# Re-spaced schedule of the per-block stages (own product, weighing, squares, degree sums) across all engines, and a reordered final weighing

A Trainium2 kernel in raw Bass, reviewed for correctness before it was run.

## The reference

~~~python
import numpy as np
import jax
import jax.numpy as jnp
def _softmax(x, axis=-1):
    return jax.nn.softmax(x, axis=axis)
def _gelu(x):
    return jax.nn.gelu(x, approximate=True)
def _silu(x):
    return jax.nn.silu(x)
def _sigmoid(x):
    return jax.nn.sigmoid(x)
def _layernorm(x, axis=-1, eps=1e-05):
    m = jnp.mean(x, axis=axis, keepdims=True)
    v = jnp.var(x, axis=axis, keepdims=True)
    return (x - m) / jnp.sqrt(v + eps)
def _scatter_add(tgt, idx, src, axis=0):
    return tgt.at[idx].add(src)
def _segment_sum(src, seg, n):
    return jax.ops.segment_sum(src, seg, n)
kernel_name = 'mk_adj_preln_d1_adj_r2_568cc6'
def setup_inputs(seed: int=0):
    np.random.seed(seed)
    _w = jnp.asarray
    def _rec_inputs():
        import jax
        import jax.numpy as jnp
        _gk = jax.random.key(seed)
        x = 7.22e-05 + 1 * jax.random.normal(jax.random.fold_in(_gk, 1), (4096, 256), jnp.float32)
        _a = jax.random.bernoulli(jax.random.fold_in(_gk, 2), 0.000488281, (4096, 4096))
        _a = jnp.logical_or(_a, jnp.eye(4096, dtype=bool))
        _af = _a.astype(jnp.float32)
        _af = _af * jax.random.uniform(jax.random.fold_in(_gk, 3), (4096, 4096), jnp.float32, 0.05, 1)
        adj = _af
        return (x, adj)
    x, adj = _rec_inputs()
    def _L0_gnn_setup():
        import jax, jax.numpy as jnp
        import numpy as np
        N = 8192
        F_IN = 256
        F_OUT = 256
        key = jax.random.key(seed)
        k = jax.random.split(key, 6)
        h = jax.random.normal(k[0], (N, F_IN), dtype=jnp.float32)
        adj = jax.random.uniform(k[1], (N, N), dtype=jnp.float32)
        W_neigh = jax.random.normal(k[2], (F_OUT, F_IN), dtype=jnp.float32) * (1.0 / np.sqrt(F_IN))
        b_neigh = jax.random.normal(k[3], (F_OUT,), dtype=jnp.float32) * 0.01
        W_self = jax.random.normal(k[4], (F_OUT, F_IN), dtype=jnp.float32) * (1.0 / np.sqrt(F_IN))
        b_self = jax.random.normal(k[5], (F_OUT,), dtype=jnp.float32) * 0.01
        return {'h': h, 'adj': adj, 'W_neigh': W_neigh, 'b_neigh': b_neigh, 'W_self': W_self, 'b_self': b_self}
    _L0_gnn_all = _L0_gnn_setup()
    _L0_gnn_in = {k: v for k, v in _L0_gnn_all.items() if k in ('W_neigh', 'b_neigh', 'W_self', 'b_self')}
    del _L0_gnn_all
    return {'x': x, 'adj': adj, 'L0_gnn_W_neigh': _L0_gnn_in['W_neigh'], 'L0_gnn_b_neigh': _L0_gnn_in['b_neigh'], 'L0_gnn_W_self': _L0_gnn_in['W_self'], 'L0_gnn_b_self': _L0_gnn_in['b_self']}
def reference(x, adj, L0_gnn_W_neigh, L0_gnn_b_neigh, L0_gnn_W_self, L0_gnn_b_self):
    import jax
    import jax.numpy as jnp
    def _L0_gnn_ref(h, adj, W_neigh, b_neigh, W_self, b_self):
        import jax, jax.numpy as jnp
        import numpy as np
        N = 8192
        F_IN = 256
        F_OUT = 256
        deg = jnp.sum(adj, axis=1, keepdims=True) + 1e-05
        adj_norm = adj / deg
        h_neigh = adj_norm @ h
        out = h_neigh @ W_neigh.T + b_neigh + h @ W_self.T + b_self
        return jax.nn.relu(out)
    h = jnp.maximum(_layernorm(x, axis=-1), 0.0)
    x = x + _L0_gnn_ref(h, adj, L0_gnn_W_neigh, L0_gnn_b_neigh, L0_gnn_W_self, L0_gnn_b_self)
    return x
_drawn_inputs = setup_inputs
def setup_inputs(seed=0):
    import zlib
    import numpy as np
    out = dict(_drawn_inputs(seed))
    spreads = {}
    factors = {'L0_gnn_b_neigh': 8.0, 'L0_gnn_b_self': 8.0}
    for name, (base, spread) in spreads.items():
        noise = np.random.default_rng([zlib.crc32(name.encode()), seed]).standard_normal(out[name].shape)
        drawn = base * np.exp(spread * noise) if base else spread * noise
        out[name] = jnp.asarray(drawn.astype(out[name].dtype))
    for name, factor in factors.items():
        out[name] = (out[name] * factor).astype(out[name].dtype)
    return out
~~~

## The kernel before

This version passed the check below.

~~~python
from contextlib import ExitStack
import concourse.bass as bass
from concourse import mybir
P = 128
ALU = mybir.AluOpType
ACT = mybir.ActivationFunctionType
AX = mybir.AxisListType
F32 = mybir.dt.float32
F32R = mybir.dt.float32r
LN_EPS = 1e-5
DEG_EPS = 1e-5
RAW = 6
RING = 4
UJ = 2
UI = 4
WARM = 9
def gnn_layer(nc, x, adj, wn, ws, bn, bs, out):
    _, T, F = x.shape
    Q, U, _, _, _ = adj.shape
    KC = F // P
    R = UI * P
    S = Q * U
    assert U * UJ == T and Q * UI == T and F == 2 * P and Q % 2 == 0 and Q == 8 and U == 16
    order = [(s % 2, s // 2) for s in range(2 * U - 4)] + [(q, u) for q in range(2) for u in range(U - 2, U)]
    order += [(s // U, s % U) for s in range(2 * U, S)]
    last_unit = [max(s for s in range(S) if order[s][0] == q) for q in range(Q)]
    PAIRS = T // 2
    by_dma = [(0, 0), (0, 1), (0, 3), (0, 5), (0, 7), (1, 0), (0, 9), (0, 11)] + [(1, u) for u in (1, 2, 4, 6, 8, 10)]
    dma_from = [5, 8, 11, 15, 18, 20, 22, 25, 27, 29, 31, 34, 37, 40]
    pre = {q: [(q, u) for u in range(4)] for q in range(4, Q)}
    pre_from = [(16 * (q - 1) + d, q, n) for q in pre for n, d in enumerate((2, 6, 10, 13))]
    by_vector = [order[s] not in by_dma and order[s] not in pre.get(order[s][0], []) for s in range(S)]
    vector_added = [sum(by_vector[:s + 1]) for s in range(S)]
    first_added = [min(s for s in range(S) if order[s][0] == q and by_vector[s]) for q in range(Q)]
    own_at = [40, 56, 68, 79, 89, 98, 108, 123]
    weigh_at = [44, 60, 72, 83, 93, 102, 114, 130]
    square_at = [30, 48] + [o - 10 for o in own_at[2:]]
    moves = [2, 3] + [2] * (Q - 2)
    degrees_at = [w + 1 for w in weigh_at[:-1]]
    product_at = [31, 46, 62, 74, 85] + [last_unit[q] + 3 for q in range(5, Q)]
    fold_at = [30, 33] + [last_unit[q] + 1 for q in range(2, Q - 1)]
    halves_at = [(32, 35), (47, 48)]
    flip_at = [37, 51, 55, 66] + [last_unit[q] + 2 for q in range(4, Q - 1)]
    runs_at = [38, 52, 65, 77, 88] + [last_unit[q] + 4 for q in range(5, Q - 1)]
    norm_at = [0, 0, 1, 2] + [2 * p - 5 for p in range(4, PAIRS)]
    make_at = [0, 2, 3] + [2 * p - 2 for p in range(3, PAIRS - 1)] + [2 * PAIRS - 5]
    split_at = [0, 2, 3] + [2 * p - 1 for p in range(3, PAIRS - 1)] + [2 * PAIRS - 4]
    with ExitStack() as ctx:
        def sb(name, shape, dt=F32):
            return ctx.enter_context(nc.sbuf_tensor(name, shape, dt))
        def sem(name):
            return ctx.enter_context(nc.semaphore(name))
        x_sb = sb("x_sb", [P, T, F])
        h_hi = sb("h_hi", [P, T, F], F32R)
        h_lo = sb("h_lo", [P, T, F], F32R)
        adj_raw = sb("adj_raw", [P, RAW, UJ, R])
        adj_hi = sb("adj_hi", [P, RING, UJ, R], F32R)
        adj_lo = sb("adj_lo", [P, RING, UJ, R], F32R)
        shared = sb("shared", [P, 4, UI * F])
        h_row = shared[:, 0, :].rearrange("p (r a f) -> p r a f", r=2, a=2)
        own = shared[:, 1, :].rearrange("p (t f) -> p t f", t=UI)
        total_dma = shared[:, 2:4, :].rearrange("p q (a r) -> p q a r", a=UJ)
        w_hi = sb("w_hi", [P, KC, 2, F], F32R)
        w_lo = sb("w_lo", [P, KC, 2, F], F32R)
        p_hi = sb("p_hi", [P, KC, R], F32R)
        p_lo = sb("p_lo", [P, KC, R], F32R)
        ht = sb("ht", [P, 2, UI, KC, P], F32R)
        total = sb("total", [P, 2, UJ, R])
        sums = sb("sums", [P, 2, R])
        fold = sb("fold", [P, P])
        in_quarter = sb("in_quarter", [P, UI, 4])
        part = sb("part", [P, R // 32])
        picked = sb("picked", [P, UI, 4])
        b_sum = sb("b_sum", [P, 1, F])
        stats = sb("stats", [P, T, 6])
        mv = sb("mv", [P, T, 2])
        rstd = sb("rstd", [P, T])
        shift = sb("shift", [P, T])
        consts = sb("consts", [P, 3, 2])
        deg = sb("deg", [P, 3, UI])
        w_raw = own[:, :, :].rearrange("p (k w) f -> p k w f", w=2)
        b_raw = sums[:, 0, :].rearrange("p (b f) -> p b f", b=2)
        banks = ctx.enter_context(nc.psum_tensor("banks", [P, 8, 512], F32))
        s_x = [sem(f"x_pair_loaded{n}") for n in range(PAIRS)]
        s_x1 = sem("x_second_tile_loaded")
        s_w = sem("w_loaded")
        s_b = sem("b_loaded")
        s_raw = [sem(f"adj_raw_loaded{r}") for r in range(RAW)]
        s_h0 = sem("first_tiles_of_h_ready")
        s_warm = sem("warm_zeroed")
        s_var = sem("first_tiles_variances")
        s_first = sem("first_tiles_offsets")
        s_fold = sem("fold_step_done")
        s_quarter = sem("in_quarter_ready")
        s_flipped = sem("sums_flipped")
        s_part = sem("part_sums_ready")
        s_consts = sem("consts_ready")
        s_whi = sem("w_hi_ready")
        s_wlo = sem("w_lo_ready")
        s_bsum = sem("b_sum_ready")
        s_stats = sem("stats_done")
        s_mv = sem("mv_done")
        s_rstd = sem("rstd_step_done")
        s_minus = sem("minus_means_ready")
        s_norm = sem("norm_ready")
        s_h = sem("h_pair_ready")
        s_hhi = sem("h_hi_ready")
        s_hlo = sem("h_lo_ready")
        s_hi = sem("adj_hi_ready")
        s_lo = sem("adj_lo_ready")
        s_add = sem("unit_added")
        s_dadd = [sem(f"unit_added_by_dma{q}") for q in range(2)]
        s_pre = [sem(f"first_units_added_by_dma{b}") for b in range(2)]
        s_used = sem("adj_unit_used")
        s_half = sem("first_feature_half_complete")
        s_phi = sem("p_hi_ready")
        s_plo = sem("p_lo_ready")
        s_square = sem("h_squares_turned")
        s_ht = sem("h_turned")
        s_own = sem("own_product_done")
        s_owned = sem("own_product_taken")
        s_ownb = sem("own_with_bias")
        s_folded = sem("total_folded")
        s_both = sem("dma_half_joined")
        s_sums = sem("degree_sums_joined")
        s_summed = sem("degrees_summed")
        s_deg = sem("degree_step_done")
        s_rdeg = sem("rdeg_ready")
        s_weighed = sem("weighed")
        s_joined = sem("rows_joined")
        s_relu = sem("relu_ready")
        s_final = sem("rows_final")
        s_last = sem("last_rows_joined")
        s_tail = [sem(f"last_rows_final{b}") for b in range(UI)]
        s_out = sem("out_stored")
        MAIN = [[0, 1], [2, 3]]
        SMALL = [4, 5]
        SUMMED = 7
        TAIL = [4, 5, 0, 1]
        block = ctx.enter_context(nc.Block())
        @block.sync
        def _(sp):
            def load_x(p):
                sp.dma_start(x_sb[:, 2 * p:2 * p + 2, :], x[:, 2 * p:2 * p + 2, :]).then_inc(s_x[p], 16)
            def load_unit(s):
                q, u = order[s]
                if s >= RAW:
                    old = s - RAW
                    if old == 0:
                        sp.wait_ge(s_used, 1)
                    else:
                        sp.wait_ge(s_hi, old)
                        sp.wait_ge(s_lo, old)
                    if by_vector[old]:
                        sp.wait_ge(s_add, vector_added[old])
                sp.dma_start(adj_raw[:, s % RAW, :, :], adj[q, u, :, :, :]).then_inc(s_raw[s % RAW], 16)
            def store_rows(q):
                rows = slice(q * UI, (q + 1) * UI)
                sp.wait_ge(s_final, q + 1)
                sp.dma_start(out[:, rows, :], x_sb[:, rows, :]).then_inc(s_out, 16)
            sp.dma_start(x_sb[:, 0, :], x[:, 0, :]).then_inc(s_x[0], 16)
            for s in range(S):
                load_unit(s)
                if s in (2, 3, 4):
                    load_x(s)
                if s >= 7 and s % 2 == 1 and (s + 3) // 2 < PAIRS:
                    load_x((s + 3) // 2)
                if s == 9:
                    sp.dma_start(w_raw[:, :, 0, :], wn).then_inc(s_w, 16)
                if s == 11:
                    sp.dma_start(w_raw[:, :, 1, :], ws).then_inc(s_w, 16)
                if s == 13:
                    sp.dma_start(b_raw[:, 0, :], bn.broadcast_to([P, F])).then_inc(s_b, 16)
                    sp.dma_start(b_raw[:, 1, :], bs.broadcast_to([P, F])).then_inc(s_b, 16)
                for q in range(Q - 1):
                    if s == weigh_at[q] + 12:
                        store_rows(q)
            for b in (0, 1, 3):
                row = slice((Q - 1) * UI + b, (Q - 1) * UI + b + 1)
                sp.wait_ge(s_tail[b], 1)
                sp.dma_start(out[:, row, :], x_sb[:, row, :]).then_inc(s_out, 16)
            sp.wait_ge(s_out, 16 * (Q - 1 + UI))
        @block.gpsimd
        def _(pool):
            def norm(p):
                cols = slice(2 * p, 2 * p + 2)
                pool.wait_ge(s_mv, p + 2)
                nc.gpsimd.tensor_tensor(rstd[:, cols], mv[:, cols, 1], consts[:, 0, :], ALU.add).then_inc(s_rstd, 1)
                pool.wait_ge(s_rstd, 2 * p)
                nc.gpsimd.tensor_tensor(rstd[:, cols], rstd[:, cols], consts[:, 1, :], ALU.pow).then_inc(s_rstd, 1)
                nc.gpsimd.tensor_tensor(shift[:, cols], mv[:, cols, 0], consts[:, 2, :], ALU.mult).then_inc(s_minus, 1)
                pool.wait_ge(s_rstd, 2 * p + 1)
                pool.wait_ge(s_minus, p - 1)
                nc.gpsimd.tensor_tensor(shift[:, cols], shift[:, cols], rstd[:, cols], ALU.mult).then_inc(s_norm, 1)
            def add_unit(n):
                q, u = by_dma[n]
                prior = sum(by_dma[m][0] == q for m in range(n))
                pool.wait_ge(s_used, dma_from[n])
                if prior >= 1:
                    pool.wait_ge(s_dadd[q], 16 * prior)
                    pool.dma_start(total_dma[:, q, :, :], adj[q, u, :, :, :], accum_op=ALU.add).then_inc(s_dadd[q], 16)
                else:
                    pool.dma_start(total_dma[:, q, :, :], adj[q, u, :, :, :]).then_inc(s_dadd[q], 16)
            def add_ahead(at, q, n):
                pool.wait_ge(s_used, at)
                if n == 0:
                    pool.wait_ge(s_folded, q - 1)
                    pool.dma_start(total[:, q % 2, :, :], adj[q, n, :, :, :]).then_inc(s_pre[q % 2], 16)
                else:
                    pool.wait_ge(s_pre[q % 2], 64 * (q // 2 - 2) + 16 * n)
                    pool.dma_start(total[:, q % 2, :, :], adj[q, n, :, :, :], accum_op=ALU.add).then_inc(s_pre[q % 2], 16)
            def make_fold(part):
                if part == 0:
                    nc.gpsimd.memset(fold[:, :], 0.0).then_inc(s_fold, 1)
                for n in range(4 * part, 4 + 3 * part):
                    pool.wait_ge(s_fold, n + 1)
                    nc.gpsimd.affine_select(out=fold[:, :], in_=fold[:, :], compare_op=ALU.not_equal, fill=1.0,
                                            base=32 * n - 96, pattern=[[-1, P]], channel_multiplier=1).then_inc(s_fold, 1)
            def add_bias(q):
                pool.wait_ge(s_owned, q + 1)
                if q == 0:
                    pool.wait_ge(s_bsum, 1)
                nc.gpsimd.tensor_tensor(own[:, :, :], own[:, :, :], b_sum[:, :, :].broadcast_to([P, UI, F]), ALU.add) \
                  .then_inc(s_ownb, 1)
            def add_x(q):
                rows = slice(q * UI, (q + 1) * UI)
                pool.wait_ge(s_relu, q + 1)
                nc.gpsimd.tensor_tensor(x_sb[:, rows, :], x_sb[:, rows, :], own[:, :, :], ALU.add).then_inc(s_final, 1)
            for n, value in enumerate((LN_EPS, -0.5, -1.0)):
                nc.gpsimd.memset(consts[:, n, :], value).then_inc(s_consts, 1)
            make_fold(0)
            pool.wait_ge(s_consts, 3)
            for n, cols in enumerate((slice(0, 1), slice(1, 2), slice(2, 4))):
                pool.wait_ge(s_var, n + 1)
                nc.gpsimd.tensor_tensor(rstd[:, cols], rstd[:, cols], consts[:, 1, 0:cols.stop - cols.start], ALU.pow) \
                  .then_inc(s_rstd, 1)
                if n == 0:
                    make_fold(1)
            for s in range(S):
                for p in range(2, PAIRS):
                    if s == norm_at[p]:
                        norm(p)
                for n in range(len(by_dma)):
                    if s == dma_from[n] + 3:
                        add_unit(n)
                for at, q, n in pre_from:
                    if s == at + 2:
                        add_ahead(at, q, n)
                for q in range(Q):
                    if s == own_at[q] + 5 and q < Q - 1:
                        add_bias(q)
                    if s == weigh_at[q] + 7 and q < Q - 1:
                        add_x(q)
            add_bias(Q - 1)
            row = (Q - 1) * UI
            pool.wait_ge(s_relu, Q)
            nc.gpsimd.tensor_tensor(x_sb[:, row, :], x_sb[:, row, :], own[:, 0, :], ALU.add).then_inc(s_tail[0], 1)
        @block.scalar
        def _(act):
            def split_unit(s):
                act.wait_ge(s_raw[s % RAW], 16 * (s // RAW + 1))
                if s >= RING:
                    act.wait_ge(s_used, s - RING + 1)
                nc.scalar.activation(adj_hi[:, s % RING, :, :], adj_raw[:, s % RAW, :, :], ACT.Copy).then_inc(s_hi, 1)
            def normalise(t, slot):
                return nc.scalar.activation(slot, x_sb[:, t, :], ACT.Relu, bias=shift[:, t:t + 1], scale=rstd[:, t:t + 1])
            def make_h(p):
                if p == 1:
                    act.wait_ge(s_first, 3)
                else:
                    act.wait_ge(s_norm, p - 1)
                    act.wait_ge(s_hlo, p - 1)
                    if p == 2:
                        act.wait_ge(s_used, 1)
                normalise(2 * p, h_row[:, p % 2, 0, :])
                normalise(2 * p + 1, h_row[:, p % 2, 1, :]).then_inc(s_h, 1)
            def make_first_h():
                for a in range(2):
                    act.wait_ge(s_first, a + 1)
                    normalise(a, h_row[:, 0, a, :]).then_inc(s_h0, 1)
            def split_h(p):
                act.wait_ge(*((s_h0, 2) if p == 0 else (s_h, p)))
                nc.scalar.activation(h_hi[:, 2 * p:2 * p + 2, :], h_row[:, p % 2, :, :], ACT.Copy).then_inc(s_hhi, 1)
            def move_squares(q, n):
                act.wait_ge(s_square, 4 * q + 4)
                if q >= 1:
                    act.wait_ge(s_own, 2 * q)
                low = 1 if q == 0 else 3
                rows = slice(32 * (n // 4), 32 * (n // 4) + 32)
                feats = slice(32 * (n % 4), 32 * (n % 4) + 32)
                nc.scalar.activation(ht[feats, :, :, :, rows].rearrange("p l t k r -> p l (t k) r"),
                                     shared[rows, 0:low + 1:low, :].rearrange("p l (n f) -> p l n f", f=P)[:, :, :, feats],
                                     ACT.Copy).then_inc(s_ht, 1)
            def take_own(q):
                act.wait_ge(s_own, 2 * q + 2)
                if q >= 1:
                    act.wait_ge(s_final, q)
                nc.scalar.activation(own[:, 0:2, :], banks[:, SMALL[0], :].rearrange("p (t f) -> p t f", t=2), ACT.Copy)
                nc.scalar.activation(own[:, 2:4, :], banks[:, SMALL[1], :].rearrange("p (t f) -> p t f", t=2), ACT.Copy) \
                  .then_inc(s_owned, 1)
            def product_high(q):
                if q >= 1:
                    act.wait_ge(s_weighed, 2 * q)
                for k in range(KC):
                    if k == 0:
                        act.wait_ge(s_half, q + 1)
                    else:
                        act.wait_ge(s_used, last_unit[q] + 1)
                    nc.scalar.activation(p_hi[:, k, :], banks[:, MAIN[q % 2][k], :], ACT.Copy).then_inc(s_phi, 1)
            def relu(q):
                act.wait_ge(s_joined, q + 1)
                nc.scalar.activation(own[:, :, :], own[:, :, :], ACT.Relu).then_inc(s_relu, 1)
            act.wait_ge(s_consts, 1)
            nc.scalar.dma_start(x_sb[:, 1, :], x[:, 1, :]).then_inc(s_x1, 16)
            nc.scalar.dma_start(x_sb[:, 2:4, :], x[:, 2:4, :]).then_inc(s_x[1], 16)
            make_first_h()
            split_h(0)
            for s in range(1, S):
                split_unit(s)
                for p in range(1, PAIRS):
                    if s == make_at[p]:
                        make_h(p)
                    if s == split_at[p]:
                        split_h(p)
                if s == 28:
                    act.wait_ge(s_w, 32)
                    nc.scalar.activation(w_hi[:, :, :, :], w_raw[:, :, :, :], ACT.Copy).then_inc(s_whi, 1)
                for q in range(Q):
                    for n in range(16):
                        if s == square_at[q] + 2 + n // moves[q]:
                            move_squares(q, n)
                    if s == min(own_at[q] + 3, S - 1):
                        take_own(q)
                    if s == product_at[q]:
                        product_high(q)
                    if s == weigh_at[q] + 6:
                        relu(q)
            product_high(Q - 1)
            act.wait_ge(s_last, 1)
            nc.scalar.activation(own[:, 0, :], own[:, 0, :], ACT.Relu).then_inc(s_relu, 1)
            act.wait_ge(s_tail[2], 1)
            row = slice((Q - 1) * UI + 2, (Q - 1) * UI + 3)
            nc.scalar.dma_start(out[:, row, :], x_sb[:, row, :]).then_inc(s_out, 16)
        @block.vector
        def _(dve):
            def statistics(tiles, need):
                for t in tiles:
                    last = nc.vector.bn_stats(stats[:, t, :], x_sb[:, t, :])
                last.then_inc(s_stats, 1)
                dve.wait_ge(s_stats, need)
                for t in tiles:
                    last = nc.vector.bn_aggr(mv[:, t, :], stats[:, t, :])
                last.then_inc(s_mv, 1)
            def pair_statistics(p):
                dve.wait_ge(s_x[p], 16)
                statistics((2 * p, 2 * p + 1), p + 2)
            def first_variances(cols, n):
                dve.wait_ge(s_mv, n)
                nc.vector.tensor_scalar(rstd[:, cols], mv[:, cols, 1], LN_EPS, None, ALU.add).then_inc(s_var, 1)
            def first_offsets(cols, n):
                dve.wait_ge(s_rstd, n)
                nc.vector.scalar_tensor_tensor(out=shift[:, cols], in0=mv[:, cols, 0], scalar=-1.0, in1=rstd[:, cols],
                                               op0=ALU.mult, op1=ALU.mult).then_inc(s_first, 1)
            def split_h(p):
                dve.wait_ge(s_hhi, p + 1)
                nc.vector.tensor_tensor(h_lo[:, 2 * p:2 * p + 2, :], h_row[:, p % 2, :, :],
                                        h_hi[:, 2 * p:2 * p + 2, :].bitcast(F32), ALU.subtract).then_inc(s_hlo, 1)
            def split_unit(s):
                r = s % RING
                dve.wait_ge(s_hi, s)
                if s >= RING:
                    dve.wait_ge(s_used, s - RING + 1)
                nc.vector.tensor_tensor(adj_lo[:, r, :, :], adj_raw[:, s % RAW, :, :], adj_hi[:, r, :, :].bitcast(F32),
                                        ALU.subtract).then_inc(s_lo, 1)
            def add_unit(s):
                q, u = order[s]
                if s == first_added[q] and q in pre:
                    dve.wait_ge(s_pre[q % 2], 64 * (q // 2 - 1))
                    nc.vector.tensor_tensor(total[:, q % 2, :, :], total[:, q % 2, :, :], adj_raw[:, s % RAW, :, :],
                                            ALU.add).then_inc(s_add, 1)
                elif s == first_added[q]:
                    if q >= 2:
                        dve.wait_ge(s_folded, q - 1)
                    nc.vector.tensor_copy(total[:, q % 2, :, :], adj_raw[:, s % RAW, :, :]).then_inc(s_add, 1)
                else:
                    dve.wait_ge(s_add, vector_added[s] - 1)
                    nc.vector.tensor_tensor(total[:, q % 2, :, :], total[:, q % 2, :, :], adj_raw[:, s % RAW, :, :],
                                            ALU.add).then_inc(s_add, 1)
            def fold_sums(q):
                dve.wait_ge(s_add, vector_added[last_unit[q]])
                if q == 0:
                    dve.wait_ge(s_bsum, 1)
                if q >= 2:
                    dve.wait_ge(s_flipped, q - 1)
                nc.vector.tensor_tensor(sums[:, q % 2, :], total[:, q % 2, 0, :], total[:, q % 2, 1, :], ALU.add) \
                  .then_inc(s_folded, 1)
            def join_half(q, a):
                dve.wait_ge(s_dadd[q], 16 * sum(b == q for b, _ in by_dma))
                if a == 0:
                    dve.wait_ge(s_folded, q + 1)
                else:
                    dve.wait_ge(s_both, 2 * q + 1)
                nc.vector.tensor_tensor(sums[:, q % 2, :], sums[:, q % 2, :], total_dma[:, q, a, :], ALU.add) \
                  .then_inc(s_both, 1)
            def flip_sums(q):
                if q < 2:
                    dve.wait_ge(s_both, 2 * q + 2)
                else:
                    dve.wait_ge(s_folded, q + 1)
                if q >= 1:
                    dve.wait_ge(s_part, q)
                nc.vector.transpose(total_dma[:, 0, 0, :], sums[:, q % 2, :]).then_inc(s_flipped, 1)
            def sum_runs(q):
                dve.wait_ge(s_flipped, q + 1)
                if q >= 1:
                    dve.wait_ge(s_summed, q)
                nc.vector.tensor_reduce(part[:, :], total_dma[:, 0, 0, :].rearrange("p (c s) -> p c s", s=32), AX.X, ALU.add) \
                  .then_inc(s_part, 1)
            def turn_squares(q, part):
                if part == 0:
                    if q == 0:
                        dve.wait_ge(s_hhi, PAIRS)
                        dve.wait_ge(s_hlo, PAIRS)
                    else:
                        dve.wait_ge(s_ht, 16 * q)
                elif q == 0:
                    dve.wait_ge(s_wlo, 1)
                elif q == 1:
                    dve.wait_ge(s_both, 4)
                source = (h_hi, h_lo)[part]
                place = 0 if part == 0 else 1 if q == 0 else 3
                for n in range(2):
                    tiles = slice(q * UI + 2 * n, q * UI + 2 * n + 2)
                    nc.vector.transpose(shared[:, place, n * 2 * F:(n + 1) * 2 * F],
                                        source[:, tiles, :].bitcast(F32).rearrange("p t f -> p (t f)")).then_inc(s_square, 1)
            def product_low(q):
                for k in range(KC):
                    dve.wait_ge(s_phi, 2 * q + k + 1)
                    nc.vector.tensor_tensor(p_lo[:, k, :], banks[:, MAIN[q % 2][k], :], p_hi[:, k, :].bitcast(F32),
                                            ALU.subtract).then_inc(s_plo, 1)
            def degrees(q):
                dve.wait_ge(s_summed, q + 1)
                if q == 0:
                    dve.wait_ge(s_quarter, 5)
                nc.vector.tensor_tensor(picked[:, :, :], banks[:, SUMMED, 0:R // 32].rearrange("p (t n) -> p t n", n=4),
                                        in_quarter[:, :, :], ALU.mult).then_inc(s_deg, 1)
                dve.wait_ge(s_deg, 3 * q + 1)
                nc.vector.tensor_reduce(deg[:, 2, :], picked[:, :, :], AX.X, ALU.add).then_inc(s_deg, 1)
                dve.wait_ge(s_deg, 3 * q + 2)
                nc.vector.tensor_scalar(deg[:, 0, :], deg[:, 2, :], DEG_EPS, None, ALU.add).then_inc(s_deg, 1)
                dve.wait_ge(s_deg, 3 * q + 3)
                nc.vector.reciprocal(deg[:, 1, :], deg[:, 0, :]).then_inc(s_rdeg, 1)
            def join_rows(q):
                dve.wait_ge(s_weighed, 2 * q + 2)
                dve.wait_ge(s_ownb, q + 1)
                dve.wait_ge(s_rdeg, q + 1)
                for t in range(UI):
                    last = nc.vector.scalar_tensor_tensor(
                        out=own[:, t, :], in0=banks[:, SMALL[t // 2], (t % 2) * F:(t % 2 + 1) * F],
                        scalar=deg[:, 1, t:t + 1], in1=own[:, t, :], op0=ALU.mult, op1=ALU.add)
                last.then_inc(s_joined, 1)
            nc.vector.memset(p_hi[:, 0, :].bitcast(F32), 0.0).then_inc(s_warm, 1)
            nc.vector.memset(in_quarter[:, :, :], 0.0).then_inc(s_quarter, 1)
            dve.wait_ge(s_quarter, 1)
            for n in range(4):
                nc.vector.memset(in_quarter[32 * n:32 * n + 32, :, n], 1.0).then_inc(s_quarter, 1)
            dve.wait_ge(s_x[0], 16)
            statistics((0,), 1)
            first_variances(slice(0, 1), 1)
            dve.wait_ge(s_x1, 16)
            statistics((1,), 2)
            first_variances(slice(1, 2), 2)
            first_offsets(slice(0, 1), 1)
            first_offsets(slice(1, 2), 2)
            pair_statistics(1)
            first_variances(slice(2, 4), 3)
            split_h(0)
            first_offsets(slice(2, 4), 3)
            split_unit(1)
            pair_statistics(2)
            split_unit(2)
            split_h(1)
            pair_statistics(3)
            for s in range(3, S):
                if s < T and (s % 2 == 0 and s < T - 2 or s == T - 3):
                    split_h(order[s][1])
                split_unit(s)
                for p in range(4, PAIRS):
                    if s == norm_at[p]:
                        pair_statistics(p)
                if by_vector[s]:
                    add_unit(s)
                if s == 29:
                    dve.wait_ge(s_whi, 1)
                    nc.vector.tensor_tensor(w_lo[:, :, :, :], w_raw[:, :, :, :], w_hi[:, :, :, :].bitcast(F32),
                                            ALU.subtract).then_inc(s_wlo, 1)
                    dve.wait_ge(s_b, 32)
                    nc.vector.tensor_tensor(b_sum[:, 0, :], b_raw[:, 0, :], b_raw[:, 1, :], ALU.add).then_inc(s_bsum, 1)
                for q in range(Q):
                    if s == square_at[q]:
                        turn_squares(q, 0)
                    if s == square_at[q] + 1:
                        turn_squares(q, 1)
                    if s == product_at[q]:
                        product_low(q)
                for q in range(Q - 1):
                    if s == fold_at[q]:
                        fold_sums(q)
                    for a in range(2):
                        if q < 2 and s == halves_at[q][a]:
                            join_half(q, a)
                    if s == flip_at[q]:
                        flip_sums(q)
                    if s == runs_at[q]:
                        sum_runs(q)
                for q in range(Q):
                    if s == weigh_at[q] + 4:
                        degrees(q)
                    if s == weigh_at[q] + 5:
                        join_rows(q)
            fold_sums(Q - 1)
            flip_sums(Q - 1)
            sum_runs(Q - 1)
            degrees(Q - 1)
            product_low(Q - 1)
            dve.wait_ge(s_ownb, Q)
            dve.wait_ge(s_rdeg, Q)
            for t in range(UI):
                dve.wait_ge(s_weighed, 2 * (Q - 1) + t + 1)
                nc.vector.scalar_tensor_tensor(out=own[:, t, :], in0=banks[:, TAIL[t], 0:F], scalar=deg[:, 1, t:t + 1],
                                               in1=own[:, t, :], op0=ALU.mult, op1=ALU.add).then_inc(s_last, 1)
            for t in range(1, UI):
                row = (Q - 1) * UI + t
                dve.wait_ge(s_last, t + 1)
                nc.vector.scalar_tensor_tensor(out=x_sb[:, row, :], in0=own[:, t, :], scalar=0.0, in1=x_sb[:, row, :],
                                               op0=ALU.max, op1=ALU.add).then_inc(s_tail[t], 1)
        @block.tensor
        def _(pe):
            def first_unit():
                for a in range(UJ):
                    pe.wait_ge(s_raw[0], 16)
                    pe.wait_ge(s_h0, a + 1)
                    for k in range(KC):
                        done = nc.tensor.matmul(banks[:, MAIN[0][k], :], h_row[:, 0, a, k * P:(k + 1) * P],
                                                adj_raw[:, 0, a, :], start=(a == 0), stop=False)
                done.then_inc(s_used, 1)
            def add_unit(s):
                q, u = order[s]
                r = s % RING
                if u == 0 and q >= 2:
                    pe.wait_ge(s_plo, 2 * (q - 1))
                for stage, (m, part) in enumerate(((h_hi, adj_hi), (h_lo, adj_hi), (h_hi, adj_lo))):
                    if stage == 0:
                        pe.wait_ge(s_hi, s)
                        if s < T:
                            pe.wait_ge(s_hhi, u + 1)
                    elif stage == 1:
                        if s < T:
                            pe.wait_ge(s_hlo, u + 1)
                    else:
                        pe.wait_ge(s_lo, s)
                    for k in range(KC):
                        for a in range(UJ):
                            j = UJ * u + a
                            done = nc.tensor.matmul(banks[:, MAIN[q % 2][k], :], m[:, j, k * P:(k + 1) * P], part[:, r, a, :],
                                                    start=(j == 0 and stage == 0), stop=False)
                done.then_inc(s_used, 1)
            def close_block(s):
                q, u = order[s]
                r = s % RING
                if s < T:
                    pe.wait_ge(s_hlo, u + 1)
                pe.wait_ge(s_lo, s)
                for k in range(KC):
                    bank = banks[:, MAIN[q % 2][k], :]
                    feats = slice(k * P, (k + 1) * P)
                    for a in range(UJ):
                        j = UJ * u + a
                        nc.tensor.matmul(bank, h_hi[:, j, feats], adj_hi[:, r, a, :], start=False, stop=False)
                        nc.tensor.matmul(bank, h_lo[:, j, feats], adj_hi[:, r, a, :], start=False, stop=False)
                        done = nc.tensor.matmul(bank, h_hi[:, j, feats], adj_lo[:, r, a, :], start=False, stop=(a == UJ - 1))
                    if k == 0:
                        done.then_inc(s_half, 1)
                done.then_inc(s_used, 1)
            def close_last(k):
                bank = banks[:, MAIN[(Q - 1) % 2][k], :]
                feats = slice(k * P, (k + 1) * P)
                for s in (S - 2, S - 1):
                    pe.wait_ge(s_lo, s)
                    for a in range(UJ):
                        j = UJ * order[s][1] + a
                        last = s == S - 1 and a == UJ - 1
                        nc.tensor.matmul(bank, h_hi[:, j, feats], adj_hi[:, s % RING, a, :], start=False, stop=False)
                        nc.tensor.matmul(bank, h_lo[:, j, feats], adj_hi[:, s % RING, a, :], start=False, stop=False)
                        done = nc.tensor.matmul(bank, h_hi[:, j, feats], adj_lo[:, s % RING, a, :], start=False, stop=last)
                if k == 0:
                    done.then_inc(s_half, 1)
                else:
                    done.then_inc(s_used, 2)
            def own_product(q):
                pe.wait_ge(s_ht, 16 * q + 16)
                if q == 0:
                    pe.wait_ge(s_wlo, 1)
                else:
                    pe.wait_ge(s_joined, q)
                for t in range(UI):
                    for k in range(KC):
                        for n, (part, w) in enumerate(((0, w_hi), (0, w_lo), (1, w_hi))):
                            last = nc.tensor.matmul(banks[:, SMALL[t // 2], (t % 2) * F:(t % 2 + 1) * F], ht[:, part, t, k, :],
                                                    w[:, k, 1, :], start=(k == 0 and n == 0), stop=(k == KC - 1 and n == 2))
                    if t % 2 == 1:
                        last.then_inc(s_own, 1)
            def sum_degrees(q):
                pe.wait_ge(s_part, q + 1)
                if q == 0:
                    pe.wait_ge(s_fold, 8)
                else:
                    pe.wait_ge(s_deg, 3 * q)
                nc.tensor.matmul(banks[:, SUMMED, 0:R // 32], fold[:, :], part[:, :], start=True, stop=True) \
                  .then_inc(s_summed, 1)
            def weigh(q):
                pe.wait_ge(s_plo, 2 * q + 2)
                pe.wait_ge(s_owned, q + 1)
                for t in range(UI):
                    cols = slice(t * P, (t + 1) * P)
                    for k in range(KC):
                        for n, (m, w) in enumerate(((p_hi, w_hi), (p_hi, w_lo), (p_lo, w_hi))):
                            last = nc.tensor.matmul(banks[:, SMALL[t // 2], (t % 2) * F:(t % 2 + 1) * F], m[:, k, cols],
                                                    w[:, k, 0, :], start=(k == 0 and n == 0), stop=(k == KC - 1 and n == 2))
                    if t % 2 == 1:
                        last.then_inc(s_weighed, 1)
            def weigh_last():
                pe.wait_ge(s_owned, Q)
                for k in range(KC):
                    pe.wait_ge(s_plo, 2 * (Q - 1) + k + 1)
                    for t in range(UI):
                        cols = slice(t * P, (t + 1) * P)
                        for n, (m, w) in enumerate(((p_hi, w_hi), (p_hi, w_lo), (p_lo, w_hi))):
                            last = nc.tensor.matmul(banks[:, TAIL[t], 0:F], m[:, k, cols], w[:, k, 0, :],
                                                    start=(k == 0 and n == 0), stop=(k == KC - 1 and n == 2))
                        if k == KC - 1:
                            last.then_inc(s_weighed, 1)
            pe.wait_ge(s_warm, 1)
            for _ in range(WARM):
                nc.tensor.matmul(banks[:, SMALL[0], :], p_hi[:, 0, 0:P], p_hi[:, 0, :], start=True, stop=True)
            first_unit()
            for s in range(1, S - 2):
                if s in last_unit:
                    close_block(s)
                else:
                    add_unit(s)
                for q in range(Q):
                    if s == own_at[q]:
                        own_product(q)
                    if s == weigh_at[q]:
                        weigh(q)
                    if q < Q - 1 and s == degrees_at[q]:
                        sum_degrees(q)
            close_last(0)
            sum_degrees(Q - 1)
            close_last(1)
            weigh_last()
def kernel(x, adj, L0_gnn_W_neigh, L0_gnn_b_neigh, L0_gnn_W_self, L0_gnn_b_self):
    import numpy as np
    import concourse.bacc as bacc
    from concourse.bass_utils import run_bass_kernel_spmd
    x, adj, wn, bn, ws, bs = (np.asarray(a) for a in (
        x, adj, L0_gnn_W_neigh, L0_gnn_b_neigh, L0_gnn_W_self, L0_gnn_b_self))
    N, F = x.shape
    T, Q, U = N // P, N // (UI * P), N // (UJ * P)
    def turned_weights(w):
        return w.T.reshape(F // P, P, F).transpose(1, 0, 2)
    arrays = {
        "x_in": x.reshape(T, P, F).transpose(1, 0, 2),
        "adj_in": adj.reshape(Q, UI * P, U, UJ, P).transpose(0, 2, 4, 3, 1),
        "w_neigh": turned_weights(wn),
        "w_self": turned_weights(ws),
        "b_neigh": bn.reshape(1, F),
        "b_self": bs.reshape(1, F),
    }
    arrays = {name: np.ascontiguousarray(a) for name, a in arrays.items()}
    nc = bacc.Bacc("TRN2", target_bir_lowering=False, num_devices=1)
    args = [nc.dram_tensor(name, a.shape, mybir.dt.from_np(a.dtype), kind="ExternalInput").ap()
            for name, a in arrays.items()]
    args.append(nc.dram_tensor("rows_out", (P, T, F), F32, kind="ExternalOutput").ap())
    gnn_layer(nc, *args)
    result = run_bass_kernel_spmd(nc, [arrays], core_ids=[0])
    rows = result.results[0]["rows_out"]
    return np.ascontiguousarray(rows.transpose(1, 0, 2)).reshape(N, F)
~~~

## The change

The change spreads the per-block epilogue more evenly over the 128 adjacency units. Blocks 2 to 6 get an 11-unit period for own product and weighing, and the transposes, moves, folds, flips, relu, residual add and stores move to match. The turning of block 1's high part is started earlier, apart from its low part, and part of the fold matrix is built after the second early `pow`. In the tail, `weigh_last` issues all `p_hi` products of a feature half first, so that TensorE works while VectorE is still producing `p_lo`.

~~~diff
--- before.py
+++ after.py
@@ -31,18 +31,18 @@
     pre_from = [(16 * (q - 1) + d, q, n) for q in pre for n, d in enumerate((2, 6, 10, 13))]
     by_vector = [order[s] not in by_dma and order[s] not in pre.get(order[s][0], []) for s in range(S)]
     vector_added = [sum(by_vector[:s + 1]) for s in range(S)]
     first_added = [min(s for s in range(S) if order[s][0] == q and by_vector[s]) for q in range(Q)]
-    own_at = [40, 56, 68, 79, 89, 98, 108, 123]
-    weigh_at = [44, 60, 72, 83, 93, 102, 114, 130]
-    square_at = [30, 48] + [o - 10 for o in own_at[2:]]
-    moves = [2, 3] + [2] * (Q - 2)
+    own_at = [40, 58, 69, 80, 91, 102, 113, 123]
+    weigh_at = [44, 62, 73, 84, 95, 106, 117, 130]
+    square_at = [(30, 31), (45, 49)] + [(o - 10, o - 9) for o in own_at[2:]]
+    move_at = [32, 50] + [o - 8 for o in own_at[2:]]
     degrees_at = [w + 1 for w in weigh_at[:-1]]
-    product_at = [31, 46, 62, 74, 85] + [last_unit[q] + 3 for q in range(5, Q)]
-    fold_at = [30, 33] + [last_unit[q] + 1 for q in range(2, Q - 1)]
+    product_at = [31, 46, 63, 75, 86] + [last_unit[q] + 3 for q in range(5, Q)]
+    fold_at = [30, 33, 50] + [last_unit[q] + 1 for q in range(3, Q - 1)]
     halves_at = [(32, 35), (47, 48)]
-    flip_at = [37, 51, 55, 66] + [last_unit[q] + 2 for q in range(4, Q - 1)]
-    runs_at = [38, 52, 65, 77, 88] + [last_unit[q] + 4 for q in range(5, Q - 1)]
+    flip_at = [37, 51, 55, 68, 82, 98, 114]
+    runs_at = [38, 52, 67, 78, 89, 100, 115]
     norm_at = [0, 0, 1, 2] + [2 * p - 5 for p in range(4, PAIRS)]
     make_at = [0, 2, 3] + [2 * p - 2 for p in range(3, PAIRS - 1)] + [2 * PAIRS - 5]
     split_at = [0, 2, 3] + [2 * p - 1 for p in range(3, PAIRS - 1)] + [2 * PAIRS - 4]
     with ExitStack() as ctx:
@@ -172,9 +172,9 @@
                 if s == 13:
                     sp.dma_start(b_raw[:, 0, :], bn.broadcast_to([P, F])).then_inc(s_b, 16)
                     sp.dma_start(b_raw[:, 1, :], bs.broadcast_to([P, F])).then_inc(s_b, 16)
                 for q in range(Q - 1):
-                    if s == weigh_at[q] + 12:
+                    if s == min(weigh_at[q] + 13, S - 1):
                         store_rows(q)
             for b in (0, 1, 3):
                 row = slice((Q - 1) * UI + b, (Q - 1) * UI + b + 1)
                 sp.wait_ge(s_tail[b], 1)
@@ -233,9 +233,9 @@
             for n, cols in enumerate((slice(0, 1), slice(1, 2), slice(2, 4))):
                 pool.wait_ge(s_var, n + 1)
                 nc.gpsimd.tensor_tensor(rstd[:, cols], rstd[:, cols], consts[:, 1, 0:cols.stop - cols.start], ALU.pow) \
                   .then_inc(s_rstd, 1)
-                if n == 0:
+                if n == 1:
                     make_fold(1)
             for s in range(S):
                 for p in range(2, PAIRS):
                     if s == norm_at[p]:
@@ -248,9 +248,9 @@
                         add_ahead(at, q, n)
                 for q in range(Q):
                     if s == own_at[q] + 5 and q < Q - 1:
                         add_bias(q)
-                    if s == weigh_at[q] + 7 and q < Q - 1:
+                    if s == weigh_at[q] + 9 and q < Q - 1:
                         add_x(q)
             add_bias(Q - 1)
             row = (Q - 1) * UI
             pool.wait_ge(s_relu, Q)
@@ -326,15 +326,15 @@
                     act.wait_ge(s_w, 32)
                     nc.scalar.activation(w_hi[:, :, :, :], w_raw[:, :, :, :], ACT.Copy).then_inc(s_whi, 1)
                 for q in range(Q):
                     for n in range(16):
-                        if s == square_at[q] + 2 + n // moves[q]:
+                        if s == move_at[q] + n // 2:
                             move_squares(q, n)
                     if s == min(own_at[q] + 3, S - 1):
                         take_own(q)
                     if s == product_at[q]:
                         product_high(q)
-                    if s == weigh_at[q] + 6:
+                    if s == weigh_at[q] + 8:
                         relu(q)
             product_high(Q - 1)
             act.wait_ge(s_last, 1)
             nc.scalar.activation(own[:, 0, :], own[:, 0, :], ACT.Relu).then_inc(s_relu, 1)
@@ -496,11 +496,11 @@
                                             ALU.subtract).then_inc(s_wlo, 1)
                     dve.wait_ge(s_b, 32)
                     nc.vector.tensor_tensor(b_sum[:, 0, :], b_raw[:, 0, :], b_raw[:, 1, :], ALU.add).then_inc(s_bsum, 1)
                 for q in range(Q):
-                    if s == square_at[q]:
+                    if s == square_at[q][0]:
                         turn_squares(q, 0)
-                    if s == square_at[q] + 1:
+                    if s == square_at[q][1]:
                         turn_squares(q, 1)
                     if s == product_at[q]:
                         product_low(q)
                 for q in range(Q - 1):
@@ -630,15 +630,21 @@
                     if t % 2 == 1:
                         last.then_inc(s_weighed, 1)
             def weigh_last():
                 pe.wait_ge(s_owned, Q)
+                pe.wait_ge(s_plo, 2 * (Q - 1) + 1)
                 for k in range(KC):
-                    pe.wait_ge(s_plo, 2 * (Q - 1) + k + 1)
+                    if k == KC - 1:
+                        pe.wait_ge(s_phi, 2 * Q)
                     for t in range(UI):
-                        cols = slice(t * P, (t + 1) * P)
-                        for n, (m, w) in enumerate(((p_hi, w_hi), (p_hi, w_lo), (p_lo, w_hi))):
-                            last = nc.tensor.matmul(banks[:, TAIL[t], 0:F], m[:, k, cols], w[:, k, 0, :],
-                                                    start=(k == 0 and n == 0), stop=(k == KC - 1 and n == 2))
+                        for n, w in enumerate((w_hi, w_lo)):
+                            nc.tensor.matmul(banks[:, TAIL[t], 0:F], p_hi[:, k, t * P:(t + 1) * P], w[:, k, 0, :],
+                                             start=(k == 0 and n == 0), stop=False)
+                    if k == KC - 1:
+                        pe.wait_ge(s_plo, 2 * Q)
+                    for t in range(UI):
+                        last = nc.tensor.matmul(banks[:, TAIL[t], 0:F], p_lo[:, k, t * P:(t + 1) * P], w_hi[:, k, 0, :],
+                                                start=False, stop=(k == KC - 1))
                         if k == KC - 1:
                             last.then_inc(s_weighed, 1)
             pe.wait_ge(s_warm, 1)
             for _ in range(WARM):
~~~

## The check

The check is the build for the chip, then a run in the instruction-level simulator with its race detector on. The run must end, and the outputs must be finite and agree with the reference within bounds. The ways it can end:

A. it passes
B. a data race: two accesses to the same memory (SBUF, PSUM or DRAM) that nothing orders, a PSUM bank conflict among them
C. a semaphore race: a wait that different increments can meet, or an increment or clear that is not ordered with a wait and can change what the wait sees
D. deadlock or hang: instructions wait on each other for ever, whether the build finds the cycle, the simulator stops, or the run times out
E. NaN or inf turns up in an output or on the way
F. wrong values: finite, but they differ from the reference by more than the check allows
G. a read of memory that was never written or still holds another tile's data, or an access out of bounds
H. the build refuses the kernel: no space, an operand or instruction that the hardware rules do not allow, or a check of the builder such as low-precision accumulation
I. the chip stops the program with an error

## The review, before the run

The sizes are T=32, Q=8, U=16 and S=128, with `last_unit` = 29, 31, 47, 63, 79, 95, 111, 127. The risk is order. aside, most steps sit at hand-chosen units, so a step placed before its producer in another engine's stream can deadlock, and a step that relied on placement alone races.

**`weigh_last`.**
- The k=0 products need `p_hi[:,0]` and `p_lo[:,0]`. `pe.wait_ge(s_plo, 15)` covers both, because `product_low(7)` itself waited for `s_phi` 15.
- The k=1 products wait for `s_phi` 16 before `p_hi[:,1]` and for `s_plo` 16 before `p_lo[:,1]`.
- All three terms remain for each k. Each bank in `TAIL` = 4, 5, 0, 1 gets one start (k=0, n=0) and one stop (the last `p_lo`), and the four groups are in different banks.
- Banks 0 and 1 were last read by `product_low(6)` (`s_plo` 14). Banks 4 and 5 were last read by `take_own(7)` (`s_owned` 8).
- `s_weighed` still ends at 14+4, in order of t, so VectorE reads one bank while TensorE writes another.

**`shared[:,0]` and `shared[:,3]`.**
- `turn_squares(1,0)` at 45 waits for `s_ht` 16; those moves run at ScalarE 32–39.
- `turn_squares(1,1)` at 49 waits for `s_both` 4, and the second join is at 48.
- From q=2 on, part 1 has no wait of its own. Part 0, one unit earlier, waits for `s_ht >= 16*q`, which covers both slots.
- Moves end at 39, 57, 68, 79, 90, 101, 112, 122. The next part 0 is at 45, 59, 70, 81, 92, 103, 113. Moves start one unit after part 1 (31→32, 49→50, … 114→115).

**`ht`.** Moves of block q wait for `s_own >= 2*q`. Own products are at 40, 58, 69, 80, 91, 102, 113 and the next moves at 50, 61, 72, 83, 94, 105, 115.

**Degree path.**
- Folds (30, 33, 50, 64, 80, 96, 112) precede flips (37, 51, 55, 68, 82, 98, 114), which precede runs (38, 52, 67, 78, 89, 100, 115). Each flip also follows the previous run (`s_part`).
- Runs 1 to 6 wait for `sum_degrees` at 45, 63, 74, 85, 96, 107, all earlier.
- The delayed fold of block 2 is safe. `add_ahead` for block 4 waits for `s_folded` 3 before rewriting `total[:,0]`, and block 3 accumulates in `total[:,1]`. By unit 50 VectorE has already waited past `vector_added[47]`.

**`p_hi`, `p_lo` and main banks.** The tightest place is block 2. TensorE unit 64 waits for `s_plo` 6 from VectorE 63, which waits for ScalarE 63. `product_high(2)` there waits for `s_weighed` 4 from TensorE 62, which waits for `take_own(1)` at ScalarE 61. The chain descends, so it costs a stall and forms no cycle. Other products (75, 86, 98, 114) follow weighs 73, 84, 95, 106 and precede their own weighs 84, 95, 106, 117.

**`own` and the small banks.**
- The chain is `take_own`, `add_bias`, `join_rows`, `relu`, `add_x`, next `take_own`, each with its own semaphore.
- Relus at ScalarE 52, 70, 81, 92, 103, 114, 125 precede the next `take_own` at 61, 72, 83, 94, 105, 116, 126. GpSimd `add_x` at 53, 71, 82, 93, 104, 115, 126 precedes the next `add_bias`.
- `own_product(q)` waits for `s_joined >= q`. Joins at 49, 67, 78, 89, 100, 111, 122 precede 58, 69, 80, 91, 102, 113, 123.

**GpSimd stream.** Every `add_ahead` waits for `s_used` below its place, and the `add_x` or `add_bias` ahead of it depends only on earlier units. First adds at 68, 84, 100, 116 find their DMAs issued at 63, 79, 95, 111. `make_fold(1)` moves, but `s_fold` still reaches 8.

**Stores.** SyncE stops at 57, 75, 86, 97, 108, 119, 127 for `add_x` work that needs units up to about 53, 71, 82, 93, 104, 115, 126, already loaded. `min(..., S - 1)` keeps block 6's store inside the loop, so `s_out` still reaches 16·11.

**Smaller points.** All lists have the required 7 or 8 entries, and `moves` has no remaining use. Numerics change only in summation order.

The place deserving least trust is the 62–64 chain around `product_at[2]`, with one unit of slack; it closes.

Chances: A 92, B 2.5, C 1, D 2.5, E 0.3, F 0.7, G 0.4, H 0.5, I 0.1.
Forecast: A

## The result

The version passed the check. It also gave the right result on a Trainium2 chip.

## An earlier try

An earlier version of this change deadlocked:

~~~text
DeadlockException: Deadlock detected!
simulate(): machine quiescent with 5 timeline(s) still parked — deadlock:
  core 0 I-5076: parked on SemWait { wait: SyncWait { sync_type: semaphore, id: 176, ant_name: Some("out_stored"), wait_mode: sem_ge_imm, wait_value: Some(176), wait_reg: None }, receive_overhead_ns: 0 }
  core 0 I-5082: parked on SemWait { wait: SyncWait { sync_type: semaphore, id: 97, ant_name: Some("barrier_Pool_Activation_PE_DVE_SP_release"), wait_mode: sem_ge_imm, wait_value: Some(1), wait_reg: None }, receive_overhead_ns: 4 }
  core 0 I-5084: parked on SemWait { wait: SyncWait { sync_type: semaphore, id: 97, ant_name: Some("barrier_Pool_Activation_PE_DVE_SP_release"), wait_mode: sem_ge_imm, wait_value: Some(1), wait_reg: None }, receive_overhead_ns: 12 }
  core 0 I-5086: parked on SemWait { wait: SyncWait { sync_type: semaphore, id: 97, ant_name: Some("barrier_Pool_Activation_PE_DVE_SP_release"), wait_mode: sem_ge_imm, wait_value: Some(1), wait_reg: None }, receive_overhead_ns: 11 }
[cut]
~~~

From that version to this one:

~~~diff
--- before.py
+++ after.py
@@ -173,7 +173,7 @@
                     sp.dma_start(b_raw[:, 0, :], bn.broadcast_to([P, F])).then_inc(s_b, 16)
                     sp.dma_start(b_raw[:, 1, :], bs.broadcast_to([P, F])).then_inc(s_b, 16)
                 for q in range(Q - 1):
-                    if s == weigh_at[q] + 13:
+                    if s == min(weigh_at[q] + 13, S - 1):
                         store_rows(q)
             for b in (0, 1, 3):
                 row = slice((Q - 1) * UI + b, (Q - 1) * UI + b + 1)
~~~

## Which parts matter

Each of these was run through the same check:

- the change without its part at lines 176 to 176 (from `if s == weigh_at[q] + 12:`) of the kernel before: deadlocked ("DeadlockException: Deadlock detected! / simulate(): machine quiescent with 5 timeline(s) still parked — deadlock: /   core 0 I-5076: parked on SemWait { wait: SyncWait { sync_type: semaphore, id: 176, ant_name: Some("out_stored"), wait_mode: sem_ge_imm, wait_value: Some(176), wait_reg: None }, receive_overhead_ns: 0 }")

## Why

**The store count decides, and runs show it.** SyncE ends with `sp.wait_ge(s_out, 16 * (Q - 1 + UI))`, which is 16·(7+4) = 176. The 176 needs seven block stores from `store_rows`, three row stores on SyncE and one on ScalarE.

The change moves `weigh_at[6]` from 114 to 117. The old test `s == weigh_at[q] + 12` gave 126 before and would now give 129, while the loop's last trip is S-1 = 127. The earlier try's `+ 13` gave 130. In both cases no trip emits `store_rows(6)`.

The waiter is the last instruction that the kernel gives SyncE. The missing increment belonged earlier in that stream, so nothing can ever supply it: `s_out` stops at 160. Both runs parked on `out_stored` with `wait_value: Some(176)`. The other parked waits shown in the earlier try's printout, which is cut, are on a barrier's release. `min(weigh_at[q] + 13, S - 1)` puts the store in trip 127, after that trip's `load_unit`, so all eleven stores exist.

That store cannot block its own input. It waits for `s_final` 7 from GpSimd's `add_x(6)` at 126, which follows the relu at ScalarE 125 and the join at VectorE 122. All their units are already loaded.

The slips below were not run.

**`product_at[2]` = 63 and `weigh_at[1]` = 62.** TensorE's unit 64 opens block 4 with `pe.wait_ge(s_plo, 2 * (q - 1))`, which is 6. `product_low(2)` supplies it, after `product_high(2)`, which waits for `s_weighed` 4 from `weigh(1)`. `weigh(1)` stands at trip 62, before unit 64 in TensorE's code. At trip 64 it would stand behind that wait, and the chain would close into a deadlock.

**`flip_at[3]` = 68.** `flip_sums(3)` waits for `s_part` 3, which `sum_runs(2)` raises on the same engine. That run moved from 65 to 67. Had the flip stayed at 66, VectorE would have waited for an instruction later in its own stream.

**`square_at[1]` = (45, 49).** The high part goes to `shared[:, 0]` and waits there only for `s_ht` 16, from moves ending at ScalarE 39. The low part overwrites `total_dma[:, 1]` and waits for `s_both` 4, raised by the join at 48. In one VectorE trip the turns come before the joins, so 48 or earlier would have blocked VectorE on itself.

**The last relu.** Relu of block 6 is at 125 and `take_own(7)` at 126, with `act.wait_ge(s_final, q)`. A relu at 127 would have stood behind a wait that depends on it.

**`weigh_last`.** `s_plo` 15 implies `s_phi` 15 only, which covers `p_hi[:, 0]`. The new `pe.wait_ge(s_phi, 2 * Q)` orders ScalarE's write of `p_hi[:, 1]` before TensorE's early read; without it the two would race. `pe.wait_ge(s_plo, 2 * Q)` covers `p_lo[:, 1]`. Each `TAIL` bank still sees one start and one stop, with its six terms in the same order as before. `s_weighed` follows a bank's last write, so VectorE reads one bank while TensorE writes another.

**What is not settled.** Only the store line was isolated. `min(weigh_at[q] + 12, S - 1)` was not run, so nothing shows that 13 is needed. No timing is shown, so the runs do not say whether the new spacing is faster.

## On a chip

The result states that this version also gave the right result on a Trainium2 chip, so for that run nothing about values is left open. The Trainium skill's PSUM page says that two engines overlapping in one bank and quadrant raise an error on the chip; the protection against that rests on the semaphores in the code. How fast the new schedule is on a chip is not shown.

## The review in hindsight

The forecast was right. The step that the runs bear out is the line on stores: "`min(..., S - 1)` keeps block 6's store inside the loop, so `s_out` still reaches 16·11." It worked out the SyncE trips up to 127 and compared the store count with the final wait, which is exactly where the earlier try and the run with that line reverted both hung.

Its place of least trust, the 62–64 chain, also holds up by the code, though no run moved it: `weigh_at[1]` could go to 63 but not to 64, so "one unit of slack" is right on that side. Counted on `product_at[2]`, the slack is larger, since the ring lets VectorE and ScalarE run a few units past a stalled TensorE.

There is one real flaw. "Numerics change only in summation order" is inaccurate: in each `TAIL` bank the terms still arrive as `p_hi`·`w_hi`, `p_hi`·`w_lo`, `p_lo`·`w_hi` for k=0 and then for k=1. Only the interleaving between banks changed. Writing out one bank's sequence before and after would have shown it, and the slip does not affect the forecast.

## What to carry to other kernels

When stages are placed by tests such as `s == base + offset` inside a bounded loop, moving a base can push the test past the last trip, and the instruction silently vanishes from the build. After any such re-spacing, evaluate the largest index of every test against the last trip. Then recount every semaphore's increments against its final wait: here one lost store left 160 against 176, and the run hung.
